# A change to a kernel

A Trainium2 kernel in raw Bass. Each change is traced through the code before it is run; then its result is given, and at the end why.

## The inputs

From the reference program:

~~~python
kernel_name = 'mk_decoder_postln_d2_seqx_r8_daa6f8'
~~~

The reference program's inputs, by name, type and shape:

~~~text
x: float32 [64, 64, 128]
ctx_1024: float32 [64, 64, 128]
mask_BxS2_bk0: bool [64, 64]
L0_attn_Wq: float32 [128, 128]
L0_attn_bq: float32 [128]
L0_attn_Wk: float32 [128, 128]
L0_attn_bk: float32 [128]
L0_attn_Wv: float32 [128, 128]
L0_attn_bv: float32 [128]
L0_attn_Wo: float32 [128, 128]
L0_attn_bo: float32 [128]
L0_attn_rel_bias: float32 [16, 257]
L0_xattn_Wq: float32 [128, 128]
L0_xattn_Wk: float32 [128, 128]
L0_xattn_Wv: float32 [128, 128]
L0_xattn_Wo: float32 [128, 128]
L0_ffn_Ws1: float32 [128, 64]
L0_ffn_Ws2: float32 [64, 128]
L0_ffn_W1: float32 [8, 128, 64]
L0_ffn_W2: float32 [8, 64, 128]
L0_ffn_Wr: float32 [128, 8]
L1_attn_proj_mat: float32 [8, 128]
L1_attn_Wq: float32 [128, 128]
L1_attn_bq: float32 [128]
L1_attn_Wk: float32 [128, 128]
L1_attn_bk: float32 [128]
L1_attn_Wv: float32 [128, 128]
L1_attn_bv: float32 [128]
L1_attn_Wo: float32 [128, 128]
L1_attn_bo: float32 [128]
L1_xattn_g1: float32 [128]
L1_xattn_b1: float32 [128]
L1_xattn_g2: float32 [128]
L1_xattn_b2: float32 [128]
L1_xattn_Wq: float32 [128, 1024]
L1_xattn_Wkv: float32 [128, 2048]
L1_xattn_Wout: float32 [1024, 128]
L1_ffn_norm1_w: float32 [128]
L1_ffn_w1: float32 [512, 128]
L1_ffn_act_scale: float32 [1]
L1_ffn_act_bias: float32 [1]
L1_ffn_norm2_w: float32 [512]
L1_ffn_w2: float32 [128, 512]
~~~

## The kernel

This version passes the check below. Parts that the changes do not touch are left out, as marked.

~~~python
from contextlib import ExitStack
import numpy as np
import concourse.bass as bass
from concourse import mybir
F32 = mybir.dt.float32
BF16 = mybir.dt.bfloat16
I32 = mybir.dt.int32
ALU = mybir.AluOpType
ACT = mybir.ActivationFunctionType
AX = mybir.AxisListType
P = 128
S = 64
B = 64
H = 16
DH = 8
NT = B * S // P
# ... lines 17 to 32 left out
def columns(widths):
    at, where = 0, {}
    for name, width in widths.items():
        where[name] = (at, at + width)
        at += width
    return where, at
# ... lines 39 to 44 left out
class Chain:
    def __init__(self, eng, sem, i, per):
        self.eng, self.sem, self.at, self.n = eng, sem, Count(i, per), 0
    def __call__(self, ins):
        self.n += 1
        ins.then_inc(self.sem, 1)
        self.eng.wait_ge(self.sem, self.at(self.n))
# ... lines 52 to 66 left out
def self_and_cross_attention_phase(nc, ctx, c, name):
    sb = lambda n, shape, dt=F32: ctx.enter_context(nc.sbuf_tensor(n, shape, dt))
    sem = lambda n: c["sem"](n)
    w, k = c["w"], c["const"]
    stream, moments, rstd, ps = c["stream"], c["moments"], c["rstd"], c["psum"]
# ... lines 72 to 78 left out
    EARLY, LATE = slice(0, 24), slice(24, NT)
# ... lines 80 to 93 left out
    a = {n: sem("a_" + n) for n in (shared + "scores softened based").split()}
    s = {n: sem("c_" + n) for n in (shared + "ctx_in0 ctx_in1 ctx_in2 staged ctx_stats ctx_measured cT_sb roped q16 qx rough").split()}
    variances, roots, inverses = sem("ac_variances"), sem("ac_roots"), sem("ac_inverses")
    with nc.Block() as block:
# ... lines 98 to 106 left out
        def _(pe):
# ... lines 108 to 128 left out
            def a_scores(n):
# ... lines 130 to 134 left out
                for b in range(2):
                    for half in range(2):
                        rows = slice(half * S, half * S + S)
# ... lines 138 to 140 left out
            def a_turn_probs(n):
# ... lines 142 to 148 left out
                for h in range(H):
                    j, rows = h // 2, slice(h % 2 * S, h % 2 * S + S)
# ... lines 151 to 184 left out
            def rough(n):
                d, t = divmod(n, 2)
                pe.wait_ge(s["kx"], n + 1)
                pe.wait_ge(s["q16"], d + 1)
                if n >= 1:
                    pe.wait_ge(s["tops"], n)
                else:
                    pe.wait_ge(a["softened"], NT)
                for b in range(2):
                    for half in range(2):
                        rows = slice(half * S, half * S + S)
                        last = nc.tensor.matmul(ps[b * S:(b + 1) * S, half, :], QT16[rows, d % DUOS, t * P + b * S:t * P + (b + 1) * S],
                                                KX[rows, n % 2, b, :, :], start=True, stop=True)
                last.then_inc(s["rough"], 1)
            def scores(n):
# ... lines 200 to 206 left out
                for b in range(2):
                    for e in range(2):
                        for half in range(2):
                            rows = slice(half * S, half * S + S)
# ... lines 211 to 250 left out
            for n in range(NT):
# ... lines 252 to 262 left out
                if n == NT - 2:
                    rough(0)
# ... lines 265 to 277 left out
            rough(1)
            for n in range(NT):
# ... lines 280 to 287 left out
                if n + 2 < NT:
                    rough(n + 2)
# ... lines 290 to 303 left out
        def _(act):
            def a_columns_of(d):
# ... lines 306 to 309 left out
                nc.scalar.copy(A["xT"][:, :], ps[:, IN, 0:W]).then_inc(a["xT_sb"], 1)
# ... lines 311 to 318 left out
            def columns_of(d):
# ... lines 320 to 323 left out
                nc.scalar.copy(C["xT"][:, :], ps[:, IN, 0:W]).then_inc(s["xT_sb"], 1)
                nc.scalar.copy(cT[:, :], ps[:, IN, W:2 * W]).then_inc(s["cT_sb"], 1)
            def queries_cast(d):
                act.wait_ge(s["proj_sb"], 2 * d + 2)
                if d >= DUOS:
                    act.wait_ge(s["rough"], 2 * (d - DUOS) + 2)
                nc.scalar.copy(QT16[:, d % DUOS, :], QT[:, d % DUOS, :]).then_inc(s["q16"], 1)
# ... lines 331 to 345 left out
            def turned_out(n, s, of):
# ... lines 347 to 349 left out
                nc.scalar.copy(of["aoT"][:, n % 2, :], ps[:, PV, 256:256 + P]).then_inc(s["aoT_sb"], 1)
# ... lines 351 to 393 left out
        def _(dve):
            def a_values(d):
# ... lines 396 to 398 left out
                for par in range(2):
                    rows = slice(par * S, par * S + S)
# ... lines 401 to 441 left out
            def values(d):
# ... lines 443 to 445 left out
                for par in range(2):
                    rows = slice(par * S, par * S + S)
# ... lines 448 to 450 left out
            def row_tops(n):
                dve.wait_ge(s["rough"], n + 1)
# ... lines 453 to 580 left out
        def _(pool):
# ... lines 582 to 604 left out
            def keys(n):
                d, t = divmod(n, 2)
                pool.wait_ge(s["proj_sb"], 2 * d + 2)
                if n >= 2:
                    pool.wait_ge(s["rough"], n - 1)
# ... lines 610 to 621 left out
def experts_and_fourier_phase(nc, ctx, c, name):
    sb = lambda n, shape, dt=F32: ctx.enter_context(nc.sbuf_tensor(f"{name}_{n}", shape, dt))
    s = {n: c["sem"](f"{name}_{n}") for n in (
        "consts lifted staged based xT_ps xT_sb k_ps k_sb v_ps v_sb q_ps q_sb z_ps reduced rounded wrapped feats kv_ps kv_sb kvT_ps kvT_sb o_ps o_sb "
        "y_ps kept steps out_read mats_in ab_ps ab_sb mask_in ctx_in var root scales var2 root2 masked latents latent_steps0 latent_steps1").split()}
    e = {n: c["sem"](f"e_{n}") for n in (
        "staged xT_ps xT_sb logits_ps logits_read gap expgap router_steps barred up relued hidden lowered out_read measured "
        "variances roots inverses").split()}
    w, ps = c["w"], c["psum"]
# ... lines 631 to 666 left out
    EARLY, LATE = slice(0, (G - 2) * T), slice((G - 2) * T, NT)
# ... lines 668 to 670 left out
    logits, best, chosen = (room[:, at:at + T * E].rearrange("p (t e) -> p t e", e=E) for at in (3072, 3104, 3136))
# ... lines 672 to 689 left out
    lat, cx, keep, drop = c["l_lat"], c["l_cx"], c["l_keep"], c["l_drop"]
# ... lines 691 to 695 left out
    with nc.Block() as block:
# ... lines 697 to 703 left out
        def _(pe):
# ... lines 705 to 770 left out
            def angles(N):
# ... lines 772 to 783 left out
                for q in range(2):
                    out = ps[:, 2 * (N % 2) + q, :]
                    rows = slice(S * q, S * q + S)
# ... lines 787 to 814 left out
            def latent_products(r):
# ... lines 816 to 821 left out
                for h in range(8 * (r % 2), 8 * (r % 2) + 8):
                    par = h % 2
                    rows = slice(par * S, par * S + S)
                    at = (h % 8 // 2) * P
                    last = nc.tensor.matmul(ps[:, 6 + par, at:at + P], mats[rows, of, h // 2, :], mats[rows, of + 1, h // 2, :],
# ... lines 827 to 841 left out
            def outputs(g, q):
# ... lines 843 to 847 left out
                for pair in range(T // 2):
                    toks = slice(pair * 2 * P, (pair + 1) * 2 * P)
# ... lines 850 to 855 left out
            def combine(g):
# ... lines 857 to 859 left out
                for t in range(T):
                    for q in range(Q4):
                        for half in range(2):
                            at = ((t % 2 * 2 + half) * Q4 + q) * P
                            toks = slice(t * P + half * S, t * P + half * S + S)
                            last = nc.tensor.matmul(ps[half * S:half * S + S, 6, t * P:(t + 1) * P], oT[:, q, toks], w("f_wo")[:, at:at + P],
# ... lines 866 to 918 left out
        def _(act):
# ... lines 920 to 922 left out
            def e_columns_of(g):
# ... lines 924 to 927 left out
                nc.scalar.copy(e_xT[:, g % 2, :], ps[:, XT, :]).then_inc(e["xT_sb"], 1)
# ... lines 929 to 942 left out
            def columns_of(g):
                act.wait_ge(s["xT_ps"], g + 1)
                nc.scalar.copy(xT[:, :], ps[:, x_bank(g), :]).then_inc(s["xT_sb"], 1)
# ... lines 946 to 971 left out
            def keep_kv(g, pair):
# ... lines 973 to 975 left out
                nc.scalar.copy(kvs[:, :, :, :], ps[:, 4:6, :].rearrange("p a (b e m) -> p (a b) e m", b=2, e=2)).then_inc(s["kv_sb"], 1)
            def keep_o(g, q):
# ... lines 978 to 980 left out
                nc.scalar.copy(oT[:, q, :], ps[:, 4 + q % 2, :]).then_inc(s["o_sb"], 1)
            def keep_products(r):
                act.wait_ge(s["ab_ps"], r + 1)
                for par in range(2):
                    heads = slice(8 * (r % 2) + par, 8 * (r % 2) + 8, 2)
                    out = (c["l_A"] if r < 2 else c["l_N"])[:, heads, :]
                    nc.scalar.activation(out, ps[:, 6 + par, :].rearrange("p (h d) -> p h d", d=P), ACT.Copy,
                                         scale=0.125 if r < 2 else 1.0).then_inc(s["ab_sb"], 1)
            def keep_turned(g, pair):
                act.wait_ge(s["kvT_ps"], 2 * g + pair + 1)
                nc.scalar.copy(kvm[:, pair, :, :, :], ps[:, 6:8, :].rearrange("p a (b e m) -> p (a b) e m", b=2, e=2)).then_inc(s["kvT_sb"], 1)
# ... lines 992 to 1044 left out
        def _(dve):
# ... lines 1046 to 1102 left out
            def values(g):
                dve.wait_ge(s["v_ps"], g + 1)
                for n in range(4):
                    odd, b = divmod(n, 2)
                    half = slice(b * S, (b + 1) * S)
# ... lines 1108 to 1134 left out
            def residual(g):
# ... lines 1136 to 1142 left out
                last.then_inc(s["steps"], 1)
                dve.wait_ge(s["steps"], g + 1)
# ... lines 1145 to 1147 left out
            def variances():
                dve.wait_ge(s["mask_in"], 16)
                nc.vector.tensor_scalar(keep[:, :], c["l_mask"][:, 0:NT], 1.0, None, ALU.mult)
# ... lines 1151 to 1230 left out
                            keys(g + 1)
                            values(g + 1)
                        if n == KEYS + 7:
                            queries(g + 1)
                if g >= 1 and n == 4:
                    residual(g - 1)
        @block.gpsimd
        def _(pool):
            nc.gpsimd.tensor_tensor(projX[:, :, :], w("f_proj").unsqueeze(1).to_broadcast([P, H, M]),
                                    c["const"]("headmask").unsqueeze(2).to_broadcast([P, H, M]), ALU.mult).then_inc(s["consts"], 1)
            for g in range(G):
                if g >= 1:
                    pool.wait_ge(s["xT_ps"], g)
                    pool.wait_ge(s["based"], g)
                if (g + 1) * T > LATE.start:
                    pool.wait_ge(e["inverses"], 3)
                if g >= 1:
                    for t in range(T):
                        tile = g * T + t
                        last = nc.gpsimd.tensor_scalar(xs[:, t, :], c["stream"][:, tile, :], c["moments"][:, tile, 0:1],
                                                       c["rstd"][:, tile:tile + 1], ALU.subtract, ALU.mult)
                    last.then_inc(s["staged"], 1)
                pool.wait_ge(s["staged"], g + 1)
                nc.gpsimd.tensor_tensor(c["stream"][:, g * T:(g + 1) * T, :], xs[:, :, :],
                                        w("f_bo").unsqueeze(1).to_broadcast([P, T, P]), ALU.add).then_inc(s["based"], 1)
            pool.wait_ge(s["latents"], 1)
            nc.gpsimd.tensor_tensor(gx[:, 1, :, :], cx[:, :, :], wide(w("l_g1")), ALU.mult).then_inc(s["latent_steps1"], 1)
            pool.wait_ge(s["latent_steps1"], 1)
            nc.gpsimd.tensor_tensor(cx[:, :, :], gx[:, 1, :, :], wide(w("l_b1")), ALU.add).then_inc(s["latent_steps1"], 1)
            pool.wait_ge(s["latent_steps1"], 2)
            pool.wait_ge(s["masked"], 1)
            nc.gpsimd.tensor_tensor(gx[:, 1, :, :], cx[:, :, :], first_two(keep), ALU.mult).then_inc(s["latent_steps1"], 1)
            pool.wait_ge(s["latent_steps1"], 3)
            pool.wait_ge(s["latent_steps0"], 4)
            nc.gpsimd.tensor_tensor(cx[:, :, :], gx[:, 0, :, :], gx[:, 1, :, :], ALU.add)
def latents_bitlinear_phase(nc, ctx, c, name, out):
    sb = lambda n, shape, dt=F32: ctx.enter_context(nc.sbuf_tensor(f"{name}_{n}", shape, dt))
    s = {n: c["sem"](f"{name}_{n}") for n in (
# ... lines 1269 to 1275 stand in the diff
    out = out.rearrange("(n k) s d -> (k s) n d", k=2)
    QB = 4
    Q = B // QB
    TQ = 2
    HID = 512
    HC = HID // P
    MAGIC = 1.5 * 2.0 ** 23
    EPS_NORM, EPS_Q = 1e-8, 1e-5
    rstd2, rstdc, keep, drop, bias = c["l_rstd2"], c["l_rstdc"], c["l_keep"], c["l_drop"], sb("bias", [P, B])
    LATE = slice((G - 1) * T, NT)
    A, N = c["l_A"], c["l_N"]
    mask = c["l_mask"]
    mags, wscale = sb("mags", [P, 2]), sb("wscale", [P, 2])
    ones32 = sb("ones32", [P, P])
    wq, wmean, eps = sb("wq", [P, 2, HID], BF16), sb("wmean", [P, 2]), sb("eps", [P, 1])
    raw = [w("b_w1"), w("b_w2")]
    craw, lat, cx = sb("craw", [P, 2, TQ, P]), c["l_lat"], c["l_cx"]
    gx = sb("gx", [P, 2, TQ, P])
    XT, XT16 = sb("XT", [P, 3, QB, 2, S]), sb("XT16", [P, 3, QB, 2, S], BF16)
    X = sb("X", [P, 2, QB, P])
    th, th16 = sb("th", [P, 2, QB, H, S]), sb("th16", [P, 2, QB, H, S], BF16)
    top = sb("top", [P, 4, PAIRS], BF16)
    prob = sb("prob", [P, 4, 2, 512])
    recip, turned, small = sb("recip", [P, 2, 512]), sb("turned", [P, 512]), sb("small", [P, 16])
    share = sb("share", [P, 2, 2, 2, 512])
    px = sb("px", [P, 2, H, QB, S])
    yT = sb("yT", [P, TQ * P])
    stats, mom1, mom3 = sb("stats", [P, TQ, 6]), sb("mom1", [P, TQ, 2]), sb("mom3", [P, TQ, 2])
    roots = sb("roots", [P, 2, TQ])
    xn, xi, xiT = sb("xn", [P, TQ, P]), sb("xi", [P, TQ, P], BF16), sb("xiT", [P, TQ * P], BF16)
    amax, xscale, deq = sb("amax", [P, TQ]), sb("xscale", [P, TQ]), sb("deq", [P, TQ])
    r, hh, hn = sb("r", [P, TQ, HID]), sb("hh", [P, TQ, HID]), sb("hn", [P, TQ, HID])
    ss2, amax2, hscale, deq2 = sb("ss2", [P, TQ]), sb("amax2", [P, TQ]), sb("hscale", [P, TQ]), sb("deq2", [P, TQ])
    hi, hiT = sb("hi", [P, TQ, HID], BF16), sb("hiT", [P, TQ, HID], BF16)
    z3, std3, normed = sb("z3", [P, TQ, P]), sb("std3", [P, TQ]), sb("normed", [P, 2, TQ, P])
    FIRST, LAST = -9, B + 26
    RO, SC, GA, SU, YB = 0, 2, 4, 6, 7
    def job(step, first):
        n, rest = divmod(step - first, QB)
        return n if rest == 0 and 0 <= n < Q else None
    def chunk(step, first):
# ... lines 1317 to 1323 stand in the diff
            def context_in(q):
                if q >= 3:
                    sp.wait_ge(s["scaled"], q - 1)
                sp.dma_start(craw[:, q % 2, :, :], c["ctx"][:, TQ * q:TQ * q + TQ, :]).then_inc(s[f"ctx_in{q % 2}"], 16)
            def spread(p):
                sp.wait_ge(s["recip"], p + 1)
                if p >= 2:
                    sp.wait_ge(s["px_sb"], 2 * p - 2)
                for n in range(4):
                    for m in range(4):
                        sp.dma_start(share[32 * m:32 * m + 32, p % 2, n // 2, n % 2, :], recip[32 * n:32 * n + 32, p % 2, :]
                                     ).then_inc(s[f"share{n // 2}{p % 2}"], 16)
            def store(q):
                sp.wait_ge(s["normed"], q + 1)
                sp.dma_start(out[:, TQ * q:TQ * q + TQ, :], normed[:, q % 2, :, :]).then_inc(s[f"stored{q % 2}"], 16)
            context_in(1)
            context_in(2)
            for i in range(FIRST, LAST):
                if i % 2 == 0 and 0 <= i - 2 < B:
                    spread((i - 2) // 2)
                if job(i, -16) is not None and job(i, -16) >= 3:
                    context_in(job(i, -16))
                if job(i, 26) is not None:
                    store(job(i, 26))
            for n in range(2):
                sp.wait_ge(s[f"stored{n}"], 16 * Q // 2)
        @block.tensor
        def _(pe):
            def banks_free(i):
                if job(i - 1, -6) is not None:
                    pe.wait_ge(s["XT_sb"], job(i - 1, -6) + 1)
                if job(i - 1, 0) is not None:
                    pe.wait_ge(s["X_sb"], job(i - 1, 0) + 1)
                if job(i - 1, 10) is not None:
                    pe.wait_ge(s["out_read"], job(i - 1, 10) + 1)
                if job(i - 1, 15) is not None:
                    pe.wait_ge(s["r_sb"], TQ * (job(i - 1, 15) + 1))
                if job(i - 1, 21) is not None:
                    pe.wait_ge(s["hiT_sb"], TQ * (job(i - 1, 21) + 1))
            def scores(b):
                q, k = divmod(b, QB)
                if b >= 1:
                    pe.wait_ge(s["exped"], b)
                pe.wait_ge(s["th_sb"], QB * (q + 1))
                for n in range(2):
                    nc.tensor.matmul(ps[:, SC + n, :], XT[:, q % 3, k, :, :], th[:, q % 2, k, 8 * n:8 * n + 8, :], start=True, stop=False)
            def shift(b):
                pe.wait_ge(s["top"], b + 1)
                for j in range(PAIRS):
                    last = nc.tensor.matmul(ps[:, SC + j // 4, (j % 4) * P:(j % 4 + 1) * P],
                                            top[:, b % 4, j:j + 1].to_broadcast([P, P]), ident16[:, :], start=False, stop=(j % 4 == 3))
                last.then_inc(s["scores"], 1)
            def heads(q, k):
                at = heads_at(q, k)
                if q >= 1:
                    pe.wait_ge(s["th_sb"], QB * q + k)
                elif k >= 2:
                    pe.wait_ge(s["th_sb"], k - 1)
                pe.wait_ge(s["XT_sb"], q + 1)
                for j in range(QB):
                    last = nc.tensor.matmul(ps[:, at + j // 2, (j % 2) * 256:(j % 2 + 1) * 256], A[:, QB * k + j, :], XT[:, q % 3, :, 1, :],
                                            start=True, stop=True)
                last.then_inc(s["th_ps"], 1)
            def gather(b):
                q, k = divmod(b, QB)
                pe.wait_ge(s["X_sb"], q + 1)
# ... lines 1390 to 1400 stand in the diff
                    for n in range(2):
                        at = 32 * (2 * b + n)
                        last = nc.tensor.matmul(ps[at:at + 32, SU, :], ones32[:, 0:32], prob[:, (2 * p + b) % 4, n, :], start=True, stop=True)
                last.then_inc(s["sums"], 1)
            def columns_in(q):
                if q >= 1:
                    pe.wait_ge(s["staged"], q)
                for t in range(TQ):
                    nc.tensor.transpose(ps[:, SC + 1, t * P:(t + 1) * P], lat[:, t, :], ident)
                for t in range(TQ):
                    last = nc.tensor.transpose(ps[:, SC + 1, 256 + t * P:256 + (t + 1) * P], cx[:, t, :], ident)
                last.then_inc(s["latT_ps"], 1)
            def keys_back(q):
                pe.wait_ge(s["XT_sb"], q + 1)
                for b in range(QB):
                    last = nc.tensor.transpose(ps[:, SC, b * P:(b + 1) * P], XT[:, q % 3, b, :, :], ident)
                last.then_inc(s["X_ps"], 1)
            def combine(q, k):
                if q == 0 and k == 0:
                    pe.wait_ge(s["wsteps"], 1)
                if k == 0:
                    pe.wait_ge(s["px_sb"], QB * q + QB)
                    if q >= 1:
                        pe.wait_ge(s["yT_sb"], q)
                for h in range(QB * k, QB * k + QB):
                    last = nc.tensor.matmul(ps[:, YB, 0:256], N[:, h, :], px[:, q % 2, h, :, :], start=(h == 0), stop=(h == H - 1))
                if k == QB - 1:
                    last.then_inc(s["y_ps"], 1)
            def turn_back(q):
                pe.wait_ge(s["yT_sb"], q + 1)
                for t in range(TQ):
                    last = nc.tensor.transpose(ps[:, SC, t * P:(t + 1) * P], yT[:, t * P:(t + 1) * P], ident)
                last.then_inc(s["yt_ps"], 1)
# ... lines 1434 to 1439 stand in the diff
                                            XT16[:, q % 3, k, :, :], start=True, stop=True)
                last.then_inc(s["rough"], 1)
            def tokens_turned(q):
                pe.wait_ge(s["x_ready"], q + 1)
                for t in range(TQ):
                    last = nc.tensor.matmul(ps[:, SU, t * P:(t + 1) * P], xi[:, t, :], ident16[:, :], start=True, stop=True)
                last.then_inc(s["x_ps"], 1)
            def hidden(q):
                pe.wait_ge(s["xiT_sb"], q + 1)
                if q == 0:
                    pe.wait_ge(s["wsteps"], 5)
                for t in range(TQ):
                    nc.tensor.matmul(ps[:, SC + t, :], xiT[:, t * P:(t + 1) * P], wq[:, 0, :], start=True, stop=True).then_inc(s["h_ps"], 1)
            def hidden_turned(q):
                pe.wait_ge(s["q_ready"], q + 1)
                for t in range(TQ):
                    for n in range(HC):
                        last = nc.tensor.matmul(ps[:, SC + t, n * P:(n + 1) * P], hi[:, t, n * P:(n + 1) * P], ident16[:, :],
                                                start=True, stop=True)
                    last.then_inc(s["q_ps"], 1)
            def down(q):
                pe.wait_ge(s["hiT_sb"], TQ * (q + 1))
                for t in range(TQ):
                    for n in range(HC):
                        last = nc.tensor.matmul(ps[:, SU, t * P:(t + 1) * P], hiT[:, t, n * P:(n + 1) * P], wq[:, 1, n * P:(n + 1) * P],
# ... lines 1465 to 1477 stand in the diff
                if job(i, 13) is not None:
                    pairs = min(max(0, (i - 2) // 2 + 1), B // 2)
                    pe.wait_ge(s["sums_read"], pairs)
                    tokens_turned(job(i, 13))
                if 0 <= i - 2 < B:
                    gather(i - 2)
                if i % 2 == 1 and 0 <= i < B:
                    if job(i, 13) is not None:
                        pe.wait_ge(s["xiT_sb"], job(i, 13) + 1)
                    if job(i - 1, 22) is not None:
                        pe.wait_ge(s["d_read"], job(i - 1, 22) + 1)
                    sums((i - 1) // 2)
                if 0 <= i < B:
                    pe.wait_ge(s["exped"], i + 1)
                if job(i, -6) is not None:
                    columns_in(job(i, -6))
                if job(i, 0) is not None:
                    keys_back(job(i, 0))
                if job(i, 10) is not None:
                    turn_back(job(i, 10))
                if job(i, 15) is not None:
                    hidden(job(i, 15))
                if job(i, 21) is not None:
                    hidden_turned(job(i, 21))
                if job(i, 22) is not None:
                    pe.wait_ge(s["sums_read"], min(i // 2, B // 2))
                    if job(i - 1, 13) is not None or job(i - 9, 13) is not None:
                        pe.wait_ge(s["xiT_sb"], min(Q, (i - 13) // QB + 1))
                    down(job(i, 22))
# ... lines 1507 to 1513 stand in the diff
                    rough(i + 1)
        @block.scalar
        def _(act):
            def exponent(b):
                act.wait_ge(s["scores"], b + 1)
                if b == 0:
                    act.wait_ge(s["masked"], 1)
                if b >= 4:
                    act.wait_ge(s["px_ps"], b - 3)
                    act.wait_ge(s["sums"], b // 2 - 1)
                nc.scalar.activation(prob[:, b % 4, :, :], ps[:, SC:SC + 2, :], ACT.Exp, bias=bias[:, b:b + 1]).then_inc(s["exped"], 1)
# ... lines 1525 to 1532 stand in the diff
                               ps[:, at:at + 2, :].rearrange("p a (h b s) -> p (a h) b s", h=2, b=QB)).then_inc(s["th_sb"], 1)
            def keep_columns(q):
                act.wait_ge(s["latT_ps"], q + 1)
                nc.scalar.copy(XT[:, q % 3, :, 1, :], ps[:, SC + 1, 0:256].rearrange("p (b s) -> p b s", s=S))
                nc.scalar.copy(XT[:, q % 3, :, 0, :], ps[:, SC + 1, 256:512].rearrange("p (b s) -> p b s", s=S)).then_inc(s["XT_sb"], 1)
                act.wait_ge(s["XT_sb"], q + 1)
                nc.scalar.copy(XT16[:, q % 3, :, :, :], XT[:, q % 3, :, :, :]).then_inc(s["XT16"], 1)
            def keep_keys(q):
                act.wait_ge(s["X_ps"], q + 1)
                nc.scalar.copy(X[:, q % 2, :, :], ps[:, SC, :].rearrange("p (b d) -> p b d", d=P)).then_inc(s["X_sb"], 1)
            def keep_y(q):
                act.wait_ge(s["y_ps"], q + 1)
                if q >= 1:
                    act.wait_ge(s["yt_ps"], q)
                nc.scalar.copy(yT[:, :], ps[:, YB, 0:256]).then_inc(s["yT_sb"], 1)
            def tokens_turned(q):
                act.wait_ge(s["x_ps"], q + 1)
                nc.scalar.copy(xiT[:, :], ps[:, SU, 0:256]).then_inc(s["xiT_sb"], 1)
            def activate(q):
                act.wait_ge(s["deq1"], q + 1)
                if q == 0:
                    act.wait_ge(s["wsteps"], 5)
                if q >= 1:
                    act.wait_ge(s["ss2"], q)
                for t in range(TQ):
                    act.wait_ge(s["h_ps"], TQ * q + t + 1)
                    nc.scalar.activation(r[:, t, :], ps[:, SC + t, :], ACT.Relu, scale=deq[:, t:t + 1]).then_inc(s["r_sb"], 1)
                act.wait_ge(s["r_sb"], TQ * q + TQ)
                nc.scalar.activation(r[:, :, :], r[:, :, :], ACT.Square).then_inc(s["squared"], 1)
            def measure(q):
                act.wait_ge(s["hh"], q + 1)
                for t in range(TQ):
                    last = nc.scalar.activation(r[:, t, :], hh[:, t, :], ACT.Square, accum_out=ss2[:, t:t + 1])
                last.then_inc(s["ss2"], 1)
            def roots_of(q1, q2, q3):
                if q1 is not None:
                    act.wait_ge(s["var1"], q1 + 1)
                    nc.scalar.activation(roots[:, :, :], roots[:, :, :], ACT.Sqrt).then_inc(s["root1"], 1)
                if q2 is not None:
                    act.wait_ge(s["ss2"], q2 + 1)
                    nc.scalar.activation(ss2[:, :], ss2[:, :], ACT.Sqrt, bias=eps[:, :], scale=1.0 / HID).then_inc(s["root2b"], 1)
                if q3 is not None:
                    act.wait_ge(s["var3"], q3 + 1)
                    nc.scalar.activation(std3[:, :], std3[:, :], ACT.Sqrt).then_inc(s["root3"], 1)
            def hidden_turned(q):
                for t in range(TQ):
                    act.wait_ge(s["q_ps"], TQ * q + t + 1)
                    nc.scalar.copy(hiT[:, t, :], ps[:, SC + t, :]).then_inc(s["hiT_sb"], 1)
# ... lines 1581 to 1584 left out
            for i in range(FIRST, LAST):
                if 0 <= i < B:
                    exponent(i)
                q, k = chunk(i, -5)
                if q is not None:
                    keep_heads(q, k)
                if job(i, 13) is not None:
                    tokens_turned(job(i, 13))
                if i % QB == 3:
                    roots_of(job(i, 11), job(i, 19), job(i, 23))
                if job(i, -6) is not None:
                    keep_columns(job(i, -6))
                if job(i, 0) is not None:
                    keep_keys(job(i, 0))
                if job(i, 15) is not None:
                    activate(job(i, 15))
                if job(i, 21) is not None:
                    hidden_turned(job(i, 21))
                if job(i, 9) is not None:
                    keep_y(job(i, 9))
                if job(i, 18) is not None:
                    measure(job(i, 18))
        @block.vector
        def _(dve):
            count = [0]
            def step(ins):
                count[0] += 1
                ins.then_inc(s["steps"], 1)
                dve.wait_ge(s["steps"], count[0])
            def prepare(q):
                if q >= 1:
                    dve.wait_ge(s[f"ctx_in{q % 2}"], 16 * ((q + 1) // 2))
                    dve.wait_ge(s["latT_ps"], q)
                for t in range(TQ if q >= 1 else 0):
                    tile = TQ * q + t
                    nc.vector.tensor_scalar(lat[:, t, :], stream[:, tile, :], moments[:, tile, 0:1], rstd2[:, tile:tile + 1],
                                            ALU.subtract, ALU.mult)
                    nc.vector.tensor_scalar(cx[:, t, :], craw[:, q % 2, t, :], momc[:, tile, 0:1], rstdc[:, tile:tile + 1],
                                            ALU.subtract, ALU.mult)
                for t in range(TQ):
                    tile = TQ * q + t
# ... lines 1626 to 1631 stand in the diff
                    dve.wait_ge(s["scores"], b - 3)
                nc.vector.tensor_reduce(top[:, b % 4, :], ps[:, RO:RO + 2, :].rearrange("p a (j n) -> p (a j) n", n=P), AX.X, ALU.max,
                                        negate=True).then_inc(s["top"], 1)
            def invert(p):
                dve.wait_ge(s["sums"], p + 1)
                if p >= 2:
                    for n in range(2):
                        dve.wait_ge(s[f"share{n}{p % 2}"], 128 * (p // 2))
                nc.vector.transpose(turned[:, :], ps[:, SU, :]).then_inc(s["sums_read"], 1)
                dve.wait_ge(s["sums_read"], p + 1)
                step(nc.vector.reciprocal(small[:, :], turned[:, :].rearrange("p (j n) -> p j n", n=32)[:, :, 0]))
                nc.vector.transpose(recip[:, p % 2, :], small[:, :].unsqueeze(2).to_broadcast([P, 16, 32])).then_inc(s["recip"], 1)
            def divide(b):
                q, k = divmod(b, QB)
                dve.wait_ge(s["px_ps"], b + 1)
                dve.wait_ge(s[f"share{b % 2}{b // 2 % 2}"], 128 * (b // 4 + 1))
                if k == 0 and q >= 2:
                    dve.wait_ge(s["y_ps"], q - 1)
                nc.vector.tensor_tensor(px[:, q % 2, :, k, :], ps[:, GA:GA + 2, :].rearrange("p a (h s) -> p (a h) s", s=S),
                                        share[:, (b // 2) % 2, b % 2, :, :].rearrange("p a (h s) -> p (a h) s", s=S),
                                        ALU.mult).then_inc(s["px_sb"], 1)
            def residual(q):
                x = stream[:, TQ * q:TQ * q + TQ, :]
                dve.wait_ge(s["yt_ps"], q + 1)
                nc.vector.tensor_tensor(x, ps[:, SC, 0:256].rearrange("p (t d) -> p t d", d=P), x, ALU.add).then_inc(s["out_read"], 1)
            def residual_moments(q):
                dve.wait_ge(s["out_read"], q + 1)
                for t in range(TQ):
                    last = nc.vector.bn_stats(stats[:, t, :], stream[:, TQ * q + t, :])
                step(last)
                for t in range(TQ):
                    last = nc.vector.bn_aggr(mom1[:, t, :], stats[:, t, :])
                step(last)
                step(nc.vector.tensor_scalar(roots[:, 0, :], mom1[:, :, 1], LN_EPS, None, ALU.add))
                step(nc.vector.reciprocal(roots[:, 1, :], roots[:, 0, :]))
                step(nc.vector.tensor_tensor(roots[:, 1, :], roots[:, 1, :], mom1[:, :, 1], ALU.mult))
                nc.vector.tensor_scalar(roots[:, 1, :], roots[:, 1, :], EPS_NORM, None, ALU.add).then_inc(s["var1"], 1)
            def quantise(values, to, scales, biggest, inverse):
# ... lines 1670 to 1712 left out
            def down_read(q):
                dve.wait_ge(s["d_ps"], q + 1)
                if q >= 1:
                    dve.wait_ge(s["normed"], q)
                for t in range(TQ):
                    last = nc.vector.scalar_tensor_tensor(z3[:, t, :], ps[:, SU, t * P:(t + 1) * P], deq2[:, t:t + 1],
                                                          stream[:, TQ * q + t, :], ALU.mult, ALU.add)
                last.then_inc(s["d_read"], 1)
            def down_moments(q):
                dve.wait_ge(s["d_read"], q + 1)
                for t in range(TQ):
                    last = nc.vector.bn_stats(stats[:, t, :], z3[:, t, :])
                step(last)
                for t in range(TQ):
                    last = nc.vector.bn_aggr(mom3[:, t, :], stats[:, t, :])
                step(last)
                nc.vector.tensor_scalar(std3[:, :], mom3[:, :, 1], LN_EPS, None, ALU.add).then_inc(s["var3"], 1)
            def normalise(q):
                dve.wait_ge(s["root3"], q + 1)
                step(nc.vector.reciprocal(std3[:, :], std3[:, :]))
                if q >= 2:
                    dve.wait_ge(s[f"stored{q % 2}"], 16 * (q // 2))
                for t in range(TQ):
                    last = nc.vector.tensor_scalar(normed[:, q % 2, t, :], z3[:, t, :], mom3[:, t, 0:1], std3[:, t:t + 1],
                                                   ALU.subtract, ALU.mult)
                last.then_inc(s["normed"], 1)
            def late_scales():
                nc.vector.tensor_scalar(rstd[:, LATE], moments[:, LATE, 1], LN_EPS, None, ALU.add).then_inc(s["stats2"], 1)
                nc.vector.tensor_scalar(bias[:, :], mask[:, NT:NT + B], 1e30, 1e30, ALU.mult, ALU.subtract).then_inc(s["masked"], 1)
                dve.wait_ge(s["root2"], 1)
                nc.vector.reciprocal(rstd[:, LATE], rstd[:, LATE]).then_inc(s["prep"], 1)
                dve.wait_ge(s["prep"], 1)
                nc.vector.tensor_tensor(rstd2[:, LATE], moments[:, LATE, 1], rstd[:, LATE], ALU.mult).then_inc(s["prep"], 1)
                dve.wait_ge(s["prep"], 2)
                nc.vector.tensor_tensor(rstd2[:, LATE], rstd2[:, LATE], rstd[:, LATE], ALU.mult).then_inc(s["prep"], 1)
                dve.wait_ge(s["prep"], 3)
                nc.vector.tensor_scalar(rstd2[:, LATE], rstd2[:, LATE], LN_EPS, None, ALU.add).then_inc(s["stats2"], 1)
                dve.wait_ge(s["root2"], 2)
                nc.vector.reciprocal(rstd2[:, LATE], rstd2[:, LATE]).then_inc(s["prep"], 1)
                dve.wait_ge(s["prep"], 4)
# ... lines 1753 to 1760 stand in the diff
            def weights_quantised():
                dve.wait_ge(s["mag_ps"], 1)
                nc.vector.tensor_scalar(wmean[:, :], ps[:, YB, 0:2], 1.0 / (P * HID), EPS_Q, ALU.mult, ALU.max).then_inc(s["wsteps"], 1)
                dve.wait_ge(s["wsteps"], 1)
                nc.vector.reciprocal(wscale[:, :], wmean[:, :]).then_inc(s["wsteps"], 1)
                dve.wait_ge(s["wsteps"], 2)
                for n in range(2):
                    last = nc.vector.tensor_scalar(r[:, n, :], raw[n], wscale[:, n:n + 1], None, ALU.mult)
                last.then_inc(s["wsteps"], 1)
                dve.wait_ge(s["wsteps"], 3)
                nc.vector.tensor_scalar(r[:, :, :], r[:, :, :], MAGIC, MAGIC, ALU.add, ALU.subtract).then_inc(s["wsteps"], 1)
                dve.wait_ge(s["wsteps"], 4)
                nc.vector.tensor_scalar(wq[:, :, :], r[:, :, :], -1.0, 1.0, ALU.max, ALU.min).then_inc(s["wsteps"], 1)
# ... lines 1774 to 1781 stand in the diff
                if job(i, 12) is not None:
                    tokens(job(i, 12))
                if job(i, 20) is not None:
                    hidden_biggest(job(i, 20))
                if job(i, 21) is not None:
                    hidden_quantised(job(i, 21))
                if job(i, 26) is not None:
                    normalise(job(i, 26))
                if job(i, 11) is not None:
                    residual_moments(job(i, 11))
                if job(i, 23) is not None:
# ... lines 1793 to 1798 stand in the diff
                    invert((i - 1) // 2)
                if job(i, 12) is not None:
                    tokens_quantised(job(i, 12))
                if job(i, 17) is not None:
                    scaled_hidden(job(i, 17))
                if job(i, 10) is not None:
                    residual(job(i, 10))
                if job(i, 22) is not None:
                    down_read(job(i, 22))
        @block.gpsimd
        def _(pool):
            wide = lambda a: a.unsqueeze(1).to_broadcast([P, TQ, P])
            group = lambda a, q: a[:, TQ * q:TQ * q + TQ].unsqueeze(2).to_broadcast([P, TQ, P])
            def prepare(q):
                pool.wait_ge(s["scaled"], q + 1)
                nc.gpsimd.tensor_tensor(gx[:, 0, :, :], lat[:, :, :], wide(w("l_g2")), ALU.mult)
                nc.gpsimd.tensor_tensor(gx[:, 1, :, :], cx[:, :, :], wide(w("l_g1")), ALU.mult).then_inc(s["prep0"], 1)
                pool.wait_ge(s["prep0"], q)
                nc.gpsimd.tensor_tensor(lat[:, :, :], gx[:, 0, :, :], wide(w("l_b2")), ALU.add)
                nc.gpsimd.tensor_tensor(cx[:, :, :], gx[:, 1, :, :], wide(w("l_b1")), ALU.add).then_inc(s["prep1"], 1)
                pool.wait_ge(s["prep1"], q)
                nc.gpsimd.tensor_tensor(gx[:, 0, :, :], cx[:, :, :], group(keep, q), ALU.mult)
                nc.gpsimd.tensor_tensor(gx[:, 1, :, :], lat[:, :, :], group(drop, q), ALU.mult).then_inc(s["prep2"], 1)
                pool.wait_ge(s["prep2"], q)
                nc.gpsimd.tensor_tensor(cx[:, :, :], gx[:, 0, :, :], gx[:, 1, :, :], ALU.add).then_inc(s["staged"], 1)
            def normed_hidden(q):
                pool.wait_ge(s["hh"], q + 1)
                if q >= 1:
                    pool.wait_ge(s["q_ready"], q)
                nc.gpsimd.tensor_tensor(hn[:, :, :], hh[:, :, :], w("b_n2").unsqueeze(1).to_broadcast([P, TQ, HID]), ALU.mult
                                        ).then_inc(s["hn"], 1)
            for i in range(FIRST, LAST):
                if job(i, -8) is not None and job(i, -8) >= 1:
                    prepare(job(i, -8))
                if job(i, 18) is not None:
                    normed_hidden(job(i, 18))
def build(nc, ins, out):
    where_w, n_w = columns(WEIGHTS)
    n_early = where_w["l_g1"][0]
    n_first = where_w["c_wq"][0]
    where_c, n_c = columns(CONST)
    with ExitStack() as ctx:
        sb = lambda n, shape, dt=F32: ctx.enter_context(nc.sbuf_tensor(n, shape, dt))
# ... lines 1842 to 1853 left out
        c = {
            "sem": semaphore,
            "w": weight, "const": lambda n: const[:, slice(*where_c[n])],
# ... lines 1857 to 1859 left out
            "psum": ctx.enter_context(nc.psum_tensor("psum", [P, 8, 512], F32)),
            "l_lat": sb("l_lat", [P, 2, P]), "l_cx": sb("l_cx", [P, 2, P]), "l_mask": sb("l_mask", [P, NT + B], mybir.dt.uint8),
# ... lines 1862 to 1879 left out
        with nc.Block() as block:
# ... lines 1881 to 1888 left out
            def _(act):
# ... lines 1890 to 1892 left out
                nc.scalar.copy(c["ident16"][:, :], c["const"]("ident"))
# ... lines 1894 to 1908 left out
def laid_out(inp):
# ... lines 1910 to 1943 left out
    mask = np.concatenate([m.reshape(NT, P).T, np.concatenate([m.T, np.ones((S, B), bool)])], 1)
# ... lines 1945 to 1959 left out
def kernel(**inputs):
# ... lines 1961 to 1965 left out
    out = nc.dram_tensor("out", (B, S, P), F32, kind="ExternalOutput").ap()
    build(nc, ins, out)
    return run_bass_kernel_spmd(nc, [{f"in_{n}": a for n, a in arrays.items()}], core_ids=[0]).results[0]["out"]
~~~

## The check

Each version is built for the chip and then run in the instruction-level simulator with its race detector on. The run must end, and the outputs must be finite and agree with the reference within bounds. A version can fail by a data race, a semaphore race, a deadlock, NaN or inf, wrong values, a read of memory that it has not written, or a refusal by the build. The simulator fills memory that was never written with NaN and refuses most reads of bytes that still belong to an earlier tile.

## Change 1, to the kernel above

~~~diff
--- before.py
+++ after.py
@@ -1269,7 +1269,7 @@
         "masked stats2 root2 prep mags mag_ps wsteps quant "
         "ctx_in0 ctx_in1 scaled prep0 prep1 prep2 staged latT_ps XT_sb XT16 X_ps X_sb th_ps th_sb rough top scores exped sums sums_read recip share00 share01 share10 share11 "
         "px_ps px_sb y_ps yT_sb yt_ps out_read var1 root1 x_ready x_ps xiT_sb deq1 h_ps r_sb squared hh ss2 root2b hn q_ready q_ps hiT_sb "
-        "d_ps d_read var3 root3 normed stored0 stored1 steps asteps").split()}
+        "d_ps d_read var3 root3 normed stored0 stored1 steps asteps ones th16").split()}
     w, ps = c["w"], c["psum"]
     stream, moments, rstd, momc = c["stream"], c["moments"], c["rstd"], c["ctx_moments"]
     ident, ident16 = c["const"]("ident"), c["ident16"]
@@ -1317,7 +1317,7 @@
         n, k = divmod(step - first, QB)
         return (n, k) if 0 <= n < Q else (None, None)
     def heads_at(q, k):
-        return GA if q == 0 and k % 2 == 1 else RO
+        return GA if (q, k) in ((0, 1), (0, 3), (1, 0)) else RO
     with nc.Block() as block:
         @block.sync
         def _(sp):
@@ -1390,11 +1390,15 @@
                 pe.wait_ge(s["exped"], b + 1)
                 if b >= 1:
                     pe.wait_ge(s["px_sb"], b)
+                else:
+                    pe.wait_ge(s["th_sb"], QB + 1)
                 for n in range(2):
                     last = nc.tensor.matmul(ps[:, GA + n, :], X[:, q % 2, k, :], prob[:, b % 4, n, :], start=True, stop=True)
                 last.then_inc(s["px_ps"], 1)
             def sums(p):
                 pe.wait_ge(s["exped"], 2 * p + 2)
+                if p == 0:
+                    pe.wait_ge(s["ones"], 1)
                 if p >= 1:
                     pe.wait_ge(s["sums_read"], p)
                 for b in range(2):
@@ -1434,6 +1438,8 @@
             def rough(b):
                 q, k = divmod(b, QB)
                 pe.wait_ge(s["th_sb"], QB * (q + 1))
+                if b == 0:
+                    pe.wait_ge(s["th16"], QB)
                 pe.wait_ge(s["XT16"], q + 1)
                 for j in range(PAIRS):
                     last = nc.tensor.matmul(ps[:, RO + j // 4, (j % 4) * P:(j % 4 + 1) * P], th16[:, q % 2, k, 2 * j:2 * j + 2, :],
@@ -1465,13 +1471,15 @@
                                                 start=(n == 0), stop=(n == HC - 1))
                 last.then_inc(s["d_ps"], 1)
             for i in range(FIRST, LAST):
-                if i == -6:
+                if i == 2:
                     pe.wait_ge(s["mags"], 1)
                     nc.tensor.matmul(ps[:, YB, 0:2], ones32[:, :], mags[:, :], start=True, stop=True).then_inc(s["mag_ps"], 1)
                 banks_free(i)
                 if 0 <= i < B:
                     scores(i)
                     shift(i)
+                if i == -1:
+                    rough(0)
                 q, k = chunk(i, -5)
                 if q is not None:
                     heads(q, k)
@@ -1507,7 +1515,7 @@
                 q, k = chunk(i, 6)
                 if q is not None:
                     combine(q, k)
-                if 0 <= i + 1 < B:
+                if 1 <= i + 1 < B:
                     q, k = chunk(i, -5)
                     if q is not None:
                         pe.wait_ge(s["th_sb"], QB * q + k + 1)
@@ -1525,8 +1533,11 @@
             def keep_heads(q, k):
                 act.wait_ge(s["th_ps"], QB * q + k + 1)
                 at = heads_at(q, k)
-                nc.scalar.copy(th[:, q % 2, :, QB * k:QB * k + QB, :].rearrange("p b h s -> p h b s"),
-                               ps[:, at:at + 2, :].rearrange("p a (h b s) -> p (a h) b s", h=2, b=QB))
+                keep = nc.scalar.copy(th[:, q % 2, :, QB * k:QB * k + QB, :].rearrange("p b h s -> p h b s"),
+                                      ps[:, at:at + 2, :].rearrange("p a (h b s) -> p (a h) b s", h=2, b=QB))
+                if q == 0:
+                    keep.then_inc(s["th_sb"], 1)
+                    return
                 if q >= 2:
                     act.wait_ge(s["rough"], QB * (q - 1))
                 nc.scalar.copy(th16[:, q % 2, :, QB * k:QB * k + QB, :].rearrange("p b h s -> p h b s"),
@@ -1626,6 +1637,10 @@
                     last = nc.vector.tensor_scalar(stream[:, tile, :], stream[:, tile, :], moments[:, tile, 0:1], rstd[:, tile:tile + 1],
                                                    ALU.subtract, ALU.mult)
                 last.then_inc(s["scaled"], 1)
+            def first_heads(k):
+                dve.wait_ge(s["th_sb"], k + 1)
+                heads = slice(QB * k, QB * k + QB)
+                nc.vector.tensor_copy(th16[:, 0, :, heads, :], th[:, 0, :, heads, :]).then_inc(s["th16"], 1)
             def row_tops(b):
                 dve.wait_ge(s["rough"], b + 1)
                 if b >= 4:
@@ -1753,8 +1768,6 @@
                 nc.vector.tensor_tensor(rstd2[:, LATE], rstd2[:, LATE], rstd[:, LATE], ALU.mult).then_inc(s["prep"], 1)
                 dve.wait_ge(s["prep"], 5)
             def weights_measured():
-                nc.vector.memset(ones32[:, :], 1.0)
-                nc.vector.memset(eps[:, :], EPS_NORM)
                 for n in range(2):
                     last = nc.vector.tensor_reduce(mags[:, n:n + 1], raw[n], AX.X, ALU.add, apply_absolute_value=True)
                 last.then_inc(s["mags"], 1)
@@ -1774,8 +1787,11 @@
             late_scales()
             for i in range(FIRST, LAST):
                 if i == -7:
+                    nc.vector.memset(eps[:, :], EPS_NORM)
+                    nc.vector.memset(ones32[:, :], 1.0).then_inc(s["ones"], 1)
+                if i == 1:
                     weights_measured()
-                if i == -3:
+                if i == 3:
                     weights_quantised()
                 if 0 <= i < B:
                     row_tops(i)
@@ -1793,6 +1809,8 @@
                     down_moments(job(i, 23))
                 if job(i, -9) is not None:
                     prepare(job(i, -9))
+                if -5 <= i < -1:
+                    first_heads(i + 5)
                 if 0 <= i - 2 < B:
                     divide(i - 2)
                 if i % 2 == 1 and 0 <= i < B:
~~~

### Trace

1. Hunks in order.
- Semaphores `ones`, `th16` added.
- `heads_at`: (1,0) now returns GA (banks 4,5) instead of RO (banks 0,1).
- `gather(0)` waits `th_sb >= 5`; `sums(0)` waits `ones >= 1`.
- `rough(0)` waits `th16 >= 4`.
- The `mags` matmul into `ps[:, YB, 0:2]` (bank 7) moves from i=-6 to i=2; `rough(0)` moves to the start of i=-1, before `heads(1,0)`.
- The tail call of `rough` starts at `rough(1)`.
- `keep_heads` for q=0 does only the `th` copy and increments `th_sb` on it.
- New DVE `first_heads(k)`: `th` to `th16`, slot 0, increments `th16`.
- The memsets of `eps` and `ones32` leave `weights_measured`, staying at i=-7; `weights_measured` moves to i=1, `weights_quantised` to i=3.
- `first_heads(0..3)` is called at i=-5..-2.

2. `th_sb` count. `chunk(i, -5)` gives (0,0)..(0,3) at i=-5..-2, (1,0) at -1, (1,1) at 0. Each `keep_heads` still increments once, so (q,k) brings `th_sb` to 4q+k+1. For q=0 the increment sits on the only PSUM read, so it still means that the bank is read.

3. Is `th16` slot 0 written before use? `first_heads(k)` waits `th_sb >= k+1`, the copy of the same heads of `th[:, 0]`. Shapes are [P,4,4,64] on both sides, fp32 to bf16, SBUF to SBUF: a legal `tensor_copy`. `rough(0)` waits `th16 >= 4`. `rough(1..3)` read slot 0 later on PE, behind that wait. The next write of `th16[:, 0]` is `keep_heads(2,k)`, behind `rough >= 4`, which follows `th16 >= 4`.

4. Can `keep_heads(2,0)` overwrite `th[:, 0]` under the DVE read? It waits `th_ps >= 9`, from `heads(2,0)` at PE i=3, issued after the `th16 >= 4` wait at i=-1. The chain is complete.

5. Banks for q=0 and (1,0). (0,0) RO, (0,1) GA, (0,2) RO behind `th_sb >= 1`, (0,3) GA behind `th_sb >= 2`. `rough(0)` writes RO behind `th_sb >= 4`; the last RO read is increment 3. `heads(1,0)` writes GA behind `th_sb >= QB*q + k` = 4, the read of (0,3). `keep_heads(1,0)` reads GA and gives 5; `gather(0)` at i=2 waits for exactly 5. `heads(1,1)` at i=0 writes RO after `shift(0)` waited `top >= 1`, so `row_tops(0)` has read RO. `rough(1)` waits `th_sb >= 6`. Both bank pairs are covered.

6. Deadlock near i=-5..-1? DVE order: `prepare(1)` at -5, then `first_heads(0)`; `prepare(2)` at -1, after `first_heads(3)`. `prepare(1)` needs `latT_ps >= 1` (PE i=-6). `heads(0,k)` needs only `XT_sb >= 1` and earlier `th_sb`. `columns_in(1)` at PE i=-2 needs `staged >= 1`, from Pool after `scaled >= 2`, given at DVE i=-5. `first_heads(3)` needs `heads(0,3)`, issued before `columns_in(1)`. ACT at i=-2 runs `keep_heads(0,3)` then `keep_columns(1)`, so `XT_sb >= 2` arrives for `heads(1,0)`. No cycle forms.

7. Deadlock at i=1..3? DVE i=1 runs `weights_measured` first, after `row_tops(0)`, which needs only `rough(0)`. PE i=2 waits `mags >= 1`: met. DVE i=3 waits `mag_ps >= 1`; the PE matmul needs PE to finish i=1 (`shift(1)` on `top >= 2`, from DVE work at or before i=1, and `sums(0)` on `exped >= 2`, from ScalarE's `exponent(1)` after `shift(1)`). PE i=3 `shift(3)` needs `row_tops(3)`, which follows `weights_quantised`; that block waits only on `mag_ps` and its own `wsteps` 1..4. Progress holds.

8. `ones32`. The memset at DVE i=-7 increments `ones`. Its first reader is now `sums(0)` at PE i=1, behind `ones >= 1`. The `mags` matmul at i=2 is issued after that wait on the same queue. Later `sums(p)` likewise.

9. The `mags` increment that follows the `eps` memset now comes only at i=1. Who orders the memset before `roots_of`'s `bias=eps[:, :]`? The first use is `job(i, 19)` = 0 at ACT i=19. ACT has by then waited `scores >= 3` in `exponent(2)`, given by `shift(2)`, issued after PE waited `ones >= 1`. That increment sits on the DVE instruction directly after the `eps` memset. The Trainium skill, "PSUM — Partial Sum Buffer", states that the VectorE queue is strict FIFO and that an engine-attached increment fires on completion. That fixes issue order; it does not state outright that the earlier write has landed, so this edge depends on the later increment covering the earlier memset. The original edge had that shape too (memset, later reduce, `mags`), and dozens of awaited DVE increments lie between i=-7 and i=19. The residual risk is small.

10. Bank 7. The `mags` matmul writes columns 0:2 at i=2; `weights_quantised` reads them and gives `wsteps` 1. The next write is `combine(0,0)` at i=6 behind `pe.wait_ge(s["wsteps"], 1)`, with `start=(h == 0)`. No other printed access to YB falls in i=2..6: `sums` uses bank 6, `gather` 4 and 5, `scores` 2 and 3. `keep_y(0)` comes at i=9 behind `y_ps`.

11. Moved uses of `r` and `wq`. `weights_quantised` uses `r` as scratch at DVE i=3; `activate(0)` at ACT i=15 waits `wsteps >= 5`, `hidden(0)` at PE i=15 too, and `down(0)` at i=22 follows on PE. Cycle test: `wsteps` 5 depends on nothing later than PE i=2. `wmean` is read in lines 1670 to 1712, which are left out; the printed calls to those functions start at `job(i, 12)`, i=12, on DVE, after many `step` waits.

12. Neighbours on DVE. `first_heads(0)` follows `prepare(1)` and touches neither `lat`, `cx` nor `stream`. `weights_measured` writes `mags` and reads `raw`, untouched by `invert`, `divide` or `row_tops`. It held no wait, so none is lost; the later read of `raw` only gains slack. The copy can lock the port shared with GpSimd, which the Trainium skill, "SBUF — State Buffer", describes as blocking only until the instruction finishes. It has a single SBUF input starting at partition 0.

13. PSUM collisions across engines. `rough(0)` writes banks 0,1 while ACT may read bank 3 (`keep_columns(1)`). `row_tops(0)` reads banks 0,1 while `heads(1,0)` writes and `keep_heads(1,0)` reads banks 4,5. `divide(0)` reads banks 4,5 behind `px_ps >= 1`, after `th_sb >= 5`. The banks are disjoint or ordered.

14. Semaphores. `ones` has one increment; `th16` has four from one engine, waited at the full 4. `th_sb` increments all come from ACT. Two more semaphores count against the 256 on the core, of which some are reserved; the total cannot be formed, since the allocation helper at lines 1842 to 1853 is left out. Last trips: `rough(63)` at i=62, heads for q>=2 on RO, unchanged.

15. Weighing. No certain fault was found. The riskiest new access is `heads(1,0)` in GA, closed before by `th_sb >= 4` and after by `pe.wait_ge(s["th_sb"], QB + 1)` in `gather(0)`. The remaining doubts rank as follows: the indirect ordering of `eps`, then the semaphore total. The forecast is a pass.

Verdict before the run: it passes the check (chance of passing: 85 in 100).

### Result

The version passed the check. It also gave the right result on a Trainium2 chip.

## Why change 1 passed

A near version failed with a data race:

~~~text
PsumBankConflict: PSUM bank conflict (core 0): Activation READ(psum) and the earlier DVE READ(psum) both use PSUM bank 0, partitions 0-31, and nothing orders them: the earlier instruction is DVE instruction #1328 and engine Activation is only synchronized with DVE instructions through #1315.
Prior Instruction I-17795 : DVE TensorCopy wait:S[l_th_ps]>=1 out=[dt.bfloat16@l_th16_set:[[8192, 128], [64, 4], [1024, 4], [1, 64]]] in=[dt.float32@psum_set:[[4096, 128], [1, 1024]]]  update:S[l_th16]++1
[cut]
~~~

From that version to this one:

~~~diff
--- before.py
+++ after.py
@@ -1380,5 +1380,4 @@
                 elif k >= 2:
                     pe.wait_ge(s["th_sb"], k - 1)
-                    pe.wait_ge(s["th16"], k - 1)
                 pe.wait_ge(s["XT_sb"], q + 1)
                 for j in range(QB):
@@ -1640,8 +1639,7 @@
                 last.then_inc(s["scaled"], 1)
             def first_heads(k):
-                dve.wait_ge(s["th_ps"], k + 1)
-                at = heads_at(0, k)
-                nc.vector.tensor_copy(th16[:, 0, :, QB * k:QB * k + QB, :].rearrange("p b h s -> p h b s"),
-                                      ps[:, at:at + 2, :].rearrange("p a (h b s) -> p (a h) b s", h=2, b=QB)).then_inc(s["th16"], 1)
+                dve.wait_ge(s["th_sb"], k + 1)
+                heads = slice(QB * k, QB * k + QB)
+                nc.vector.tensor_copy(th16[:, 0, :, heads, :], th[:, 0, :, heads, :]).then_inc(s["th16"], 1)
             def row_tops(b):
                 dve.wait_ge(s["rough"], b + 1)
~~~

The change takes the bf16 copy of the first heads off ScalarE and gives it to VectorE, and the source of that copy was the weak place. The near version's `first_heads` waited only `dve.wait_ge(s["th_ps"], k + 1)` and read `ps[:, at:at + 2, :]`. The `th` copy in `keep_heads` is released by the same `th_ps` value and reads the same banks. For k=0, `heads_at(0, 0)` is `RO` = 0, which fits "PSUM bank 0, partitions 0-31". The message names the DVE TensorCopy I-17795 into `l_th16_set`; the Activation read is likely that `th` copy.

The deciding rule comes from the Trainium skill, "PSUM — Partial Sum Buffer": two engines on one bank and quadrant at once collide, read against read included, and colliding reads can return wrong data. The message agrees with it.

The passing version waits `dve.wait_ge(s["th_sb"], k + 1)` and copies from `th[:, 0, :, heads, :]` in SBUF. ScalarE is then the only reader of the q=0 head products in PSUM. `th_sb` alone frees the bank, so `heads` needs no `pe.wait_ge(s["th16"], k - 1)`. The other exposed spot, `heads(1,0)` in `GA`, is closed by `th_sb` 4 before it and `QB + 1` = 5 in `gather(0)` (not run without them).

The trace in hindsight. One detail of step 13 is false: `banks_free(-1)` waits `XT_sb >= 2` before `rough(0)`, so `keep_columns(1)` has already read bank 3 by then; its conclusion on the banks stands. Step 3 decided it: `first_heads` reads SBUF behind `th_sb`. Steps 2, 5 and 13 kept the banks ordered. Step 15 ranked `heads(1,0)` as riskiest, and no step noted that the SBUF source is what avoids a second PSUM reader, the fault of the near run.

Step 11 rested on left-out lines for the readers of `wmean`. Step 14 rested on them for the semaphore total, which the successful build settles. Step 9's `eps` ordering was accepted by the race detector; on the chip the result was right, which shows no harm in that run rather than a guarantee.

To carry over. When one of two PSUM evacuations moves to another engine, check whether both engines now read the same bank and quadrant behind the same producer semaphore; two reads collide too. A copy taken from the first engine's SBUF result, behind that engine's increment, leaves the bank a single reader.
